# Patch embedding, attention, soft experts, selective scan and top-two expert layer

A Trainium2 kernel in raw Bass, and a series of changes to it. Each change is traced through the code, then its result is given.

The kernel runs a whole network tower in one block, with a separate program for each engine and semaphores as the only order between them. The tensor engine makes the products and transposes in eight PSUM banks, the scalar and vector engines move them out, apply functions and normalise, the Pool engine fills and adds, and the sync queue loads weights and moves rows. Most stages share one large SBUF tensor, `ar`, whose columns are cut into views that are reused as stages end. The vector engine orders its own dependent steps through `link`, which raises `dve_step` and waits for it. The 64 soft experts run as 16 quads in four rounds over a ring of four weight slots.

## The inputs

The reference program's inputs, by name, type and shape:

~~~text
x: float32 [16, 3, 96, 96]
L0_tok_W_proj: float32 [192, 768]
L0_tok_b_proj: float32 [192]
L0_attn_w_qkv: float32 [192, 576]
L0_attn_w_out: float32 [192, 192]
L0_attn_b_out: float32 [192]
L0_attn_ln_g: float32 [192]
L0_attn_ln_b: float32 [192]
L0_ffn_phi: float32 [192, 64, 1]
L0_ffn_scale: float32 [1]
L0_ffn_w1: float32 [64, 192, 768]
L0_ffn_b1: float32 [64, 768]
L0_ffn_w2: float32 [64, 768, 192]
L0_ffn_b2: float32 [64, 192]
L1_attn_in_proj_w: float32 [384, 192]
L1_attn_x_proj_w: float32 [44, 192]
L1_attn_dt_proj_w: float32 [192, 12]
L1_attn_dt_proj_b: float32 [192]
L1_attn_A_log: float32 [192, 16]
L1_attn_D_param: float32 [192]
L1_attn_out_proj_w: float32 [192, 384]
L1_attn_conv_x_w: float32 [192, 1, 4]
L1_attn_conv_z_w: float32 [192, 1, 4]
L1_ffn_ln_gamma: float32 [192]
L1_ffn_ln_beta: float32 [192]
L1_ffn_router_w: float32 [192, 8]
L1_ffn_w1: float32 [8, 192, 768]
L1_ffn_w2: float32 [8, 768, 192]
~~~

## The kernel

This version passes the check below. Parts that the changes do not touch are left out, as marked.

~~~python
import numpy as np
import concourse.bass as bass
from concourse import mybir
from contextlib import ExitStack
B, L, D = 16, 36, 192
T = B * L
PD = 768
H = D // 2
NH, HD = 12, 16
NE, FF = 64, 768
NS, DTR, TAPS = 16, 12, 4
NX, TOPK = 8, 2
LN_EPS = 1e-5
LOG1P_MAX = 0.125
LOG1P = (0.15590593948099316, -0.2454479896579373, 0.3331359025735257, -0.4999969678046037, 0.9999999925054689)
RSQRT_GUESS = float(0x5F3759DF)
PAIR = 2 * L
NT = T // PAIR
KP = PD // 128
QUAD = 4
NQ = NE // QUAD
RING = 4
ROUNDS = NQ // RING
NFT = 3
KF = FF // 128
HALF = B // 2
TH = HALF * L
CC = D // 64
XD = DTR + 2 * NS
NG = 4
TT = 5
TP = TT * 128
LAST = T - (TT - 1) * 128
C_ID, C_HEAD, C_VM, C_BM, C_IOTA = 0, 128, 134, 326, 328
C_W = 336
W_QKV, W_OUT, W_PHI, W_RT, W_PHIS = 0, 3 * D, 4 * D, 4 * D + NE, 4 * D + NE + NX
W_W = 4 * D + NE + NX
R_BP, R_LG, R_LB, R_FG, R_FB = range(5)
K_CX, K_CZ, K_D, K_DT, K_AL, K_SC = 0, 12, 24, 27, 30, 78
K_W = 79
S_IN, S_XP, S_DT, S_OUT = 0, 768, 1032, 1416
S_W = S_OUT + 2 * CC * D
def build_tower(nc, patches, w_patch, consts, half_w, rows, cols, b1t, b2n, scan_w, w1q, w2q, f1, f2, out):
    fp32 = mybir.dt.float32
    ALU = mybir.AluOpType
    ACT = mybir.ActivationFunctionType
    AX = mybir.AxisListType.X
    ds = bass.ds
    MULT, ADD, SUB, MAX = ALU.mult, ALU.add, ALU.subtract, ALU.max
    ctx = ExitStack()
    with ctx:
        def sb(name, shape, dt=fp32):
            return ctx.enter_context(nc.sbuf_tensor(name, shape, dt))
        def sem(name):
            return ctx.enter_context(nc.semaphore(name))
# ... lines 56 to 75 left out
        wpa = ring[3][:, KP * T:KP * (T + D)].rearrange("p (k d) -> p k d", k=KP)
        def view(first, end, pattern=None, rows_=128, **kw):
            v = ar[0:rows_, first:end]
            return v.rearrange(pattern, **kw) if pattern else v
        xn = view(0, 1536, "p (t d) -> p t d", rows_=PAIR, t=NT)
        ysn = view(0, 1536, "p (t d) -> p t d", t=NT)
        xT = view(1536, 2688, "p (k t) -> p k t", k=2)
        TQ = T + 28
        qT = view(2688, 2688 + 2 * TQ, "p (k t) -> p k t", k=2)
        kT = view(3896, 5048, "p (k t) -> p k t", rows_=H, k=2)
        kbd = view(5048, 5912, "p (g h t) -> p g h t", g=2, h=6)
        xR = [view(5912 + 432 * n, 6344 + 432 * n, "p (k b r l) -> p k b r l", k=2, b=2, r=3) for n in range(2)]
        prob = [view(6776 + 432 * n, 7208 + 432 * n, "p (h k) -> p h k", h=NH) for n in range(2)]
        pT = view(7640, 8152, "p (g t) -> p g t", g=4)
        vbd = [view(8152 + 384 * n, 8536 + 384 * n, "p (b d) -> p b d", b=2) for n in range(2)]
        osb = view(8920, 9112)
        oT = view(9112, 10264, "p (k t) -> p k t", k=2)
        XS = view(1536, 4608, "p (a c e b) -> p a c e b", a=NE // 2, c=3, e=2)
        Lc = view(4608, 5120, "p (t n) -> p t n", rows_=PAIR, t=NT)
        Ld = view(5120, 5696, "p (b m) -> p b m", rows_=NE, b=B)
        cbd = view(6464, 7488, "p (t b n) -> p t b n", rows_=PAIR, t=NT, b=2)
        dbd = view(8192, 9216, "p (t b n) -> p t b n", rows_=PAIR, t=NT, b=2)
        cT = view(9216, 9792, "p (t m) -> p t m", t=NT)
        XSq = [view(9792 + 192 * n, 9984 + 192 * n, "p (a c m) -> p a c m", a=2, c=3) for n in range(2)]
        hs = [view(7680 + 384 * n, 8064 + 384 * n) for n in range(2)]
        hb = view(8448, 8832, "p (t g b) -> p t g b", t=NFT, g=8)
        hg = view(8832, 9216, "p (t g b) -> p t g b", t=NFT, g=8)
        ysb = view(5696, 5696 + RING * D, "p (s d) -> p s d", s=RING)
        sw = ring[1][:, 0:S_W]
        w_in = sw[:, S_IN:S_IN + 768].rearrange("p (k c d) -> p k c d", k=2, c=2 * CC)
        w_xp = sw[:, S_XP:S_XP + 264].rearrange("p (c e) -> p c e", c=CC)
        w_dt = sw[0:2 * XD, S_DT:S_DT + 384].rearrange("p (c d) -> p c d", c=CC)
        w_so = sw[:, S_OUT:S_OUT + 2 * CC * D].rearrange("p (c d) -> p c d", c=2 * CC)
        o1 = [S_W]
        def slot1(n, p=128):
            o1[0] += n
            return ring[1][0:p, o1[0] - n:o1[0]]
        u = slot1(CC * TH).rearrange("p (c b l) -> p c b l", c=CC, b=HALF)
        du = slot1(CC * TH).rearrange("p (c t) -> p c t", c=CC)
        delta = slot1(CC * TH).rearrange("p (c t) -> p c t", c=CC)
# ... lines 116 to 126 left out
        GW = NG * TH
# ... lines 128 to 139 left out
        ps = [ctx.enter_context(nc.psum_tensor(f"ps{k}", [128, 512], fp32)) for k in range(8)]
# ... lines 141 to 168 left out
            "z_ready", "ybd_zero", "yb_ready", "so_done"))
        (hB_pad, tk_ready, tk_turned, tkT_ready, logit_done, rt_shift, rt_exp, up_done, silu_done, down_done,
         expert_added) = map(sem, (
            "hB_pad", "tk_ready", "tk_turned", "tkT_ready", "logit_done", "rt_shift", "rt_exp", "up_done", "silu_done",
            "down_done", "expert_added"))
        ys_dram = nc.dram_tensor("ys_dram", (NE, B, D), fp32, kind="Internal").ap()
        NUNIT = (NS // NG) * CC
        PADS = 8
        COMB = (0, 1, 4, 5)
        SO = (0, 1, 2, 6, 7)
        XS_BANKS = ((4, 5, 6), (7, 0, 1))
        XS_PARTS = ((0, 0, 128, 0, 0), (1, 0, 64, 128, 0), (1, 64, 64, 0, 1), (2, 0, 128, 64, 1))
        def slot_inputs(half, n):
            c, p0, m, _, e = XS_PARTS[n]
            bs = slice(half * HALF, (half + 1) * HALF)
            return (XS[p0:p0 + m, :, c, e, bs].rearrange("p a b -> p b a"), ps[XS_BANKS[half][c]][p0:p0 + m, half * 4 * NE:(half + 1) * 4 * NE].rearrange("p (b a) -> p b a", b=HALF))
        block = ctx.enter_context(nc.Block())
        @block.sync
        def _(sp_):
            for k in range(3):
                sp_.dma_start(wpa[:, 2 * k:2 * k + 2, :], w_patch[:, 2 * k:2 * k + 2, :]).then_inc(patch_loaded[k], 16)
                sp_.dma_start(pat[:, 2 * k:2 * k + 2, :], patches[:, 2 * k:2 * k + 2, :]).then_inc(patch_loaded[k], 16)
            sp_.dma_start(row[:, :, :], rows).then_inc(row_loaded, 16)
            sp_.dma_start(hw[:, :, :], half_w).then_inc(hw_loaded, 16)
            sp_.dma_start(col[:, :], cols).then_inc(col_loaded, 16)
            sp_.dma_start(b1[:, :, :, :], b1t).then_inc(bias_loaded, 16)
            sp_.dma_start(b2[:, :], b2n).then_inc(bias_loaded, 16)
            def load_quad(s, quad):
                sp_.dma_start(ring[s][:, 0:W1N], w1q[quad, :, :]).then_inc(w1_loaded[s], 16)
                sp_.dma_start(ring[s][:, W1N:2 * W1N], w2q[quad, :, :]).then_inc(w2_loaded[s], 16)
            def store_ys(s, quad):
                sp_.wait_ge(ys_ready, quad + 1)
                for q in range(QUAD):
                    p0 = 32 * q + B * (q % 2)
                    sp_.dma_start(ys_dram[ds(QUAD * quad + q, 1), :, :].rearrange("a b d -> (a b) d"), ysb[p0:p0 + B, s, :]).then_inc(ys_stored[s], 16)
            def load_ys(n0, n1):
                for s in range(RING):
                    sp_.wait_ge(ys_stored[s], 16 * n1 // RING)
                for odd in range(2):
                    sp_.dma_start(ysn[64 * odd + n0:64 * odd + n1, :, :], ys_dram[n0:n1, odd:B:2, :]).then_inc(ys_moved, 16)
# ... lines 209 to 231 left out
            for t in range(NT):
                a, end = PAIR * t, PAIR * (t + 1)
                while a < end:
                    m = min(end, (a // 128 + 1) * 128) - a
                    sp_.dma_start(hB[a % 128:a % 128 + m, a // 128, :], hA[a - PAIR * t:a - PAIR * t + m, t, :]).then_inc(resid_moved, 16)
                    a += m
                    n += 1
# ... lines 239 to 244 left out
            sp_.wait_ge(expert_added, TT * NX)
            sp_.dma_start(out[0:(TT - 1) * 128, :].rearrange("(t p) d -> p t d", p=128), hB[:, 0:TT - 1, :]).then_inc(out_stored, 16)
            sp_.dma_start(out[(TT - 1) * 128:T, :], hB[0:LAST, TT - 1, :]).then_inc(out_stored, 16)
            sp_.wait_ge(out_stored, 32)
        NMOVE = 0
# ... lines 250 to 254 left out
        YMOVE = 4
        @block.gpsimd
        def _(gp):
            gp.memset(ones[:, :], 1.0).then_inc(padded, 1)
            gp.wait_ge(padded, 1)
            for first, end, value in ((1536, 3896, 1.0), (9112, 10264, 1.0), (5048, 5912, 0.0), (5912, 6776, 1.0), (7640, 8152, 1.0), (8152, 8920, 0.0)):
                gp.memset(ar[96:128, first:end], value).then_inc(padded, 1)
            gp.wait_ge(padded, PADS - 1)
            gp.memset(qT[0:H, :, T:TQ], 0.0).then_inc(padded, 1)
# ... lines 264 to 266 left out
            def pool_link(ins):
                nonlocal steps
                ins.then_inc(pool_step, 1)
                steps += 1
                gp.wait_ge(pool_step, steps)
            def add_attention(g):
                two = slice(2 * g, 2 * g + 2)
                gp.wait_ge(an_ready, g + 1)
                pool_link(nc.gpsimd.tensor_tensor(xn[:, two, :], xn[:, two, :], row[0:PAIR, R_LG:R_LG + 1, :].to_broadcast([PAIR, 2, D]), MULT))
                pool_link(nc.gpsimd.tensor_tensor(xn[:, two, :], xn[:, two, :], row[0:PAIR, R_LB:R_LB + 1, :].to_broadcast([PAIR, 2, D]), ADD))
                nc.gpsimd.tensor_tensor(hA[:, two, :], hA[:, two, :], xn[:, two, :], ADD).then_inc(h1_ready, 1)
            gp.wait_ge(qk_saved, 8)
            for t in range(NT):
# ... lines 280 to 292 left out
            gp.wait_ge(h1_ready, 3)
            gp.memset(ar[:, 2688:4608], 0.0).then_inc(xs_zero, 1)
            gp.wait_ge(lc_done, 2)
            gp.memset(ar[:, 1536:2688], 0.0).then_inc(xs_zero, 1)
            gp.wait_ge(xs_ready, 8)
            gp.tensor_copy(XSq[0], XS[:, 0:2, :, :, :].rearrange("p a c e b -> p a c (e b)")).then_inc(xsq_ready, 1)
            gp.tensor_copy(XSq[1], XS[:, 2:4, :, :, :].rearrange("p a c e b -> p a c (e b)")).then_inc(xsq_ready, 1)
            with gp.Fori(0, (NQ - 2) // 2) as r:
                for s in range(2):
                    gp.wait_ge(h_done, 2 * r + s + 1)
                    gp.tensor_copy(XSq[s], XS[:, ds(4 * r + (4 + 2 * s), 2), :, :, :].rearrange("p a c e b -> p a c (e b)")).then_inc(xsq_ready, 1)
            gp.wait_ge(xsq_ready, NQ)
            gp.memset(ar[96:128, 1536:2688], 1.0).then_inc(xT_padded, 1)
            for n in range(2 * NS):
                if n in (0, 30):
                    gp.wait_ge(ys_done, NQ - 3 if n == 0 else NQ - 2)
                e = DTR + (n % 2) * NS + n // 2
                ins = nc.gpsimd.tensor_copy(sel[n].rearrange("p (b d) -> p b d", b=2), ident[0:2 * XD, e:XD + e + 1:XD].rearrange("p (b a) -> p b a", a=1).to_broadcast([2 * XD, 2, 64]))
            ins.then_inc(sel_ready, 1)
            gp.wait_ge(sel_ready, 1)
            gp.wait_ge(comb_done, 4)
            gp.memset(hB[LAST:128, TT - 1, :], 0.0).then_inc(hB_pad, 1)
            gp.wait_ge(hB_pad, 1)
            gp.memset(ybd[:, :, :], 0.0).then_inc(ybd_zero, 1)
# ... lines 317 to 333 left out
        def _(act):
            A = nc.scalar.activation
            act.dma_start(cst[:, :], consts).then_inc(cst_loaded, 16)
            def save_turned(n0, tiles):
                for t in tiles:
                    act.wait_ge(x_turned, n0 + t + 1)
                    A(xT[0:H, :, PAIR * t:PAIR * (t + 1)], ps[t][0:H, 0:2 * PAIR].rearrange("p (k t) -> p k t", k=2), ACT.Copy).then_inc(xT_ready, 1)
            def triple(t):
                if t >= 2:
                    act.wait_ge(v_done, t - 1)
                for k in range(2):
                    ins = A(xR[t % 2][0:H, k, :, :, :], xT[0:H, k, PAIR * t:PAIR * (t + 1)].rearrange("p (b a l) -> p b a l", b=2, a=1).to_broadcast([H, 2, 3, L]), ACT.Copy)
                ins.then_inc(xR_ready, 1)
            act.wait_ge(padded, PADS)
            for half in range(2):
                save_turned(0, range(4 * half, 4 * half + 4))
                for c in (0, 2):
                    n = 4 * half + c
                    act.wait_ge(qk_done, n + 1)
                    A((qT if c < 2 else kT)[0:H, c % 2, half * TH:(half + 1) * TH], ps[n][0:H, 0:TH], ACT.Copy).then_inc(qk_saved, 1)
            act.wait_ge(xT_ready, NT)
            triple(0)
            for i in range(NT + 2):
                if 1 <= i <= NT:
                    t = i - 1
                    act.wait_ge(p_turned, t + 1)
                    if t >= 1:
                        act.wait_ge(av_done, t)
                    A(pT[0:3 * L], ps[2][0:3 * L, :].rearrange("p (g t) -> p g t", g=4), ACT.Copy).then_inc(pT_ready, 1)
                if i + 1 < NT:
                    triple(i + 1)
                if i < NT:
                    act.wait_ge(shifted, i + 1)
                    A(prob[i % 2], prob[i % 2], ACT.Exp, scale=HD ** -0.5).then_inc(exp_done, 1)
                if 2 <= i < NT + 2:
                    t = i - 2
                    act.wait_ge(o_turned, t + 1)
                    A(oT[0:H, :, PAIR * t:PAIR * (t + 1)].rearrange("p k (b l) -> p k b l", b=2),
                      ps[5][0:H, 0:256].rearrange("p (k b l) -> p k b l", k=2, b=2)[:, :, :, 0:L], ACT.Copy).then_inc(oT_ready, 1)
            save_turned(NT, range(NT))
            for half in range(2):
                act.wait_ge(sm_shift, half + 1)
                bs = slice(half * HALF, (half + 1) * HALF)
                A(Ld[:, bs, :], Ld[:, bs, :], ACT.Exp).then_inc(sm_exp, 1)
            act.wait_ge(xs_zero, 2)
            for half in range(2):
                for n in (0, 1):
                    act.wait_ge(xs_done, 4 * half + n + 1)
                    dst, src = slot_inputs(half, n)
                    A(dst, src, ACT.Copy).then_inc(xs_ready, 1)
            act.wait_ge(sm_shift, 3)
            A(Lc, Lc, ACT.Exp).then_inc(sm_exp, 1)
            def hidden(r):
                for s in range(RING):
                    act.wait_ge(h_done, RING * r + s + 1)
                    A(hs[s % 2], ps[s % 2][:, 0:NFT * 128], ACT.Copy).then_inc(h_saved, 1)
                    act.wait_ge(b1_added, RING * r + s + 1)
                    A(hg, hb, ACT.Gelu).then_inc(gelu_done, 1)
            hidden(0)
            for n in range(2):
                act.wait_ge(c_turned, n + 1)
                A(cT[:, 4 * n:4 * n + 4, :], ps[6 + n][:, 0:4 * PAIR].rearrange("p (t m) -> p t m", t=4), ACT.Copy).then_inc(cT_ready, 1)
            with act.Fori(1, ROUNDS) as r:
                hidden(r)
            save_turned(2 * NT, range(NT))
            A(negA, col[:, K_AL:K_AL + CC * NS], ACT.Exp).then_inc(act_step, 1)
            for c in range(CC):
                act.wait_ge(in_done, CC + c + 1)
                A(zr[:, c, :, :], ps[CC + c][:, 0:TH].rearrange("p (b l) -> p b l", b=HALF), ACT.Copy).then_inc(z_saved, 1)
            for c in range(CC):
                act.wait_ge(conv_ready, c + 1)
                A(u[:, c, :, :], u[:, c, :, :], ACT.Silu).then_inc(u_ready, 1)
            act.wait_ge(xd_done, 1)
            A(xd, ps[6][0:2 * XD, 0:TH], ACT.Copy).then_inc(xd_saved, 1)
            act.wait_ge(sp_t, 1)
            A(sp[1], sp[0], ACT.Abs).then_inc(sp_act, 1)
            act.wait_ge(sp_act, 1)
            A(sp[1], sp[1], ACT.Exp, scale=-1.0).then_inc(sp_act, 1)
            act.wait_ge(sp_act, 2)
            A(delta, sp[1], ACT.Ln, bias=1.0).then_inc(sp_act, 1)
            bc = [0]
            def save_bc(upto):
                while bc[0] < upto:
                    n = bc[0]
                    act.wait_ge(bc_done, n + 1)
                    A((Bb if n % 2 == 0 else Cb)[:, n // 2, :], ps[6 + n % 2][:, 0:TH], ACT.Copy).then_inc(bc_saved, 1)
                    bc[0] += 1
            act.wait_ge(dA_zeroed, 2)
# ... lines 422 to 437 left out
            for half in range(2):
                p0 = 64 * half
                A(ybd[p0:p0 + 64, CC:2 * CC, half * TH:(half + 1) * TH], zc[p0:p0 + 64, :, :, :].rearrange("p c b l -> p c (b l)"), ACT.Silu).then_inc(z_ready, 1)
            for t in range(TT):
                act.wait_ge(tk_turned, t + 1)
                A(tkT[0:H, :, 128 * t:128 * (t + 1)], ps[t][0:H, 0:256].rearrange("p (k t) -> p k t", k=2), ACT.Copy).then_inc(tkT_ready, 1)
            act.wait_ge(rt_shift, 1)
            A(rt[1], rt[0], ACT.Exp).then_inc(rt_exp, 1)
            with act.Fori(0, NX // 2) as r:
                for s in range(2):
# ... lines 448 to 452 left out
        def _(dve):
            V = nc.vector
            chain = [0]
            def link(ins):
                ins.then_inc(dve_step, 1)
                chain[0] += 1
                dve.wait_ge(dve_step, chain[0])
            def rsqrt(p, n, first=0):
                z, t, y = (rs[k][0:p, first:first + n] for k in (0, 4, 3))
                link(V.tensor_scalar(y.bitcast(mybir.dt.int32), z.bitcast(mybir.dt.int32), -0.5, RSQRT_GUESS, MULT, ADD))
                for _ in range(3):
                    link(V.tensor_tensor(t, y, y, MULT))
                    link(V.scalar_tensor_tensor(out=t, in0=t, scalar=-0.5, in1=z, op0=MULT, op1=MULT))
                    link(V.scalar_tensor_tensor(out=y, in0=t, scalar=1.5, in1=y, op0=ADD, op1=MULT))
            def statistics(x, p, t0, n):
                for t in range(n):
                    ins = V.bn_stats(bn[0:p, t0 + t, :], x[:, t, :])
                link(ins)
                for t in range(n):
                    ins = V.bn_aggr(mv[0:p, t0 + t, :], bn[0:p, t0 + t, :])
                link(ins)
            def deviations(x, p, t0, n):
                statistics(x, p, t0, n)
                link(V.tensor_scalar(rs[0][0:p, t0:t0 + n], mv[0:p, t0:t0 + n, 1], LN_EPS, None, ADD))
                rsqrt(p, n, t0)
            def normalise(dst, x, p, t0, n):
                for t in range(n):
                    yield V.tensor_scalar(dst[:, t, :], x[:, t, :], mv[0:p, t0 + t, 0:1], rs[3][0:p, t0 + t:t0 + t + 1], SUB, MULT)
            def norm_in_halves(produce):
                n = NT // 2
                for half in range(2):
                    four = slice(half * n, (half + 1) * n)
                    produce(half)
                    deviations(hA[:, four, :], PAIR, half * n, n)
                    for ins in normalise(xn[:, four, :], hA[:, four, :], PAIR, half * n, n):
                        ins.then_inc(xn_ready, 1)
            def rowof(k, p, n):
                return row[0:p, k:k + 1, :].to_broadcast([p, n, D])
            dve.wait_ge(row_loaded, 16)
            def embedding(half):
                for t in range(4 * half, 4 * half + 4):
                    dve.wait_ge(embedded, t + 1)
                    ins = V.tensor_tensor(hA[:, t, :], ps[t][0:PAIR, 0:D], row[0:PAIR, R_BP, :], ADD)
                link(ins)
            norm_in_halves(embedding)
            dve.wait_ge(hw_loaded, 16)
            phi = hw[:, :, W_PHI:W_PHI + NE]
            V.tensor_tensor(phin[:, :, :], phi, phi, MULT).then_inc(phi_sq, 1)
            def unit_rows(t0, n):
                dve.wait_ge(h1_ready, min((t0 + n) // 2, 3))
                x = hA[:, t0:t0 + n, :]
                statistics(x, PAIR, t0, n)
                var, z = mv[0:PAIR, t0:t0 + n, 1], rs[0][0:PAIR, t0:t0 + n]
                link(V.tensor_scalar(z, var, LN_EPS, 1e-24, ADD, MULT))
                link(V.scalar_tensor_tensor(out=z, in0=var, scalar=float(D), in1=z, op0=MULT, op1=MAX))
                rsqrt(PAIR, n, t0)
                for ins in normalise(xn[:, t0:t0 + n, :], x, PAIR, t0, n):
                    ins.then_inc(xn_ready, 1)
            dve.wait_ge(padded, PADS)
            for half in range(2):
                for c in (1, 3):
                    n = 4 * half + c
                    dve.wait_ge(qk_done, n + 1)
                    V.tensor_copy((qT if c < 2 else kT)[0:H, c % 2, half * TH:(half + 1) * TH], ps[n][0:H, 0:TH]).then_inc(qk_saved, 1)
            for i in range(NT + 3):
                if i < NT:
                    dve.wait_ge(v_done, i + 1)
                    if i >= 2:
                        dve.wait_ge(av_done, i - 1)
                    V.tensor_tensor(vbd[i % 2][0:3 * L], ps[3][0:3 * L, 0:2 * D].rearrange("p (b d) -> p b d", b=2),
                                    cst[0:3 * L, C_VM:C_VM + D].rearrange("p (a d) -> p a d", a=1).to_broadcast([3 * L, 2, D]), MULT).then_inc(vbd_ready, 1)
                    dve.wait_ge(scores_done, i + 1)
                    s3 = ps[i % 2][:, 0:NH * L].rearrange("p (h k) -> p h k", h=NH)
                    link(V.tensor_reduce(mxs[:, 0, :], s3, AX, MAX))
                    if i >= 2:
                        dve.wait_ge(p_turned, i - 1)
                    V.tensor_tensor(prob[i % 2], s3, mxs[:, 0, :].rearrange("p (h a) -> p h a", a=1).to_broadcast([128, NH, L]), SUB).then_inc(shifted, 1)
                if i == 1:
                    dve.wait_ge(phi_sum, 1)
# ... lines 532 to 534 left out
                    link(V.tensor_scalar(rs[3][:, 0:NE], rs[3][:, 0:NE], col[:, K_SC:K_SC + 1], None, MULT))
                    V.tensor_tensor(phin[:, :, :], phi, rs[3][:, 0:NE].rearrange("p (a n) -> p a n", a=1).to_broadcast([128, 2, NE]), MULT).then_inc(phi_ready, 1)
                g = (i - 4) // 2
                if 1 <= i <= NT:
# ... lines 539 to 543 left out
                                    mxs[:, 2 + t % 2, :].rearrange("p (h a) -> p h a", a=1).to_broadcast([128, NH, HD]), MULT).then_inc(o_ready, 1)
                if i >= 4 and i % 2 == 0:
                    dve.wait_ge(y_done, 2 * g + 2)
                    y2 = ps[6 + g % 2][0:PAIR, 0:2 * D].rearrange("p (t d) -> p t d", t=2)
                    deviations(y2, PAIR, 2 * g, 2)
                    for ins in normalise(xn[:, 2 * g:2 * g + 2, :], y2, PAIR, 2 * g, 2):
                        pass
                    ins.then_inc(an_ready, 1)
                if i < NT:
                    dve.wait_ge(exp_done, i + 1)
                    link(V.tensor_reduce(mxs[:, 1, :], prob[i % 2], AX, ADD))
                    link(V.reciprocal(mxs[:, 2 + i % 2, :], mxs[:, 1, :]))
                if i >= 7 and i % 2 == 1:
                    unit_rows(i - 7, 2)
            two = slice(NT - 2, NT)
            dve.wait_ge(an_ready, NT // 2)
            link(V.tensor_tensor(xn[:, two, :], xn[:, two, :], rowof(R_LG, PAIR, 2), MULT))
            link(V.tensor_tensor(xn[:, two, :], xn[:, two, :], rowof(R_LB, PAIR, 2), ADD))
            link(V.tensor_tensor(hA[:, two, :], hA[:, two, :], xn[:, two, :], ADD))
            unit_rows(NT // 2, NT // 2)
            mxd, smd = rs[0][0:NE, 0:B], rs[1][0:NE, 0:B]
            def dispatch_shift(half):
                dve.wait_ge(ld_done, half + 1)
                bs = slice(half * HALF, (half + 1) * HALF)
                l3 = ps[half][0:NE, 0:TH].rearrange("p (b m) -> p b m", b=HALF)
                link(V.tensor_reduce(mxd[:, bs], l3, AX, MAX))
                V.tensor_tensor(Ld[:, bs, :], l3, mxd[:, bs].rearrange("p (b a) -> p b a", a=1).to_broadcast([NE, HALF, L]), SUB).then_inc(sm_shift, 1)
            def dispatch_divide(half):
                dve.wait_ge(sm_exp, half + 1)
                bs = slice(half * HALF, (half + 1) * HALF)
                link(V.tensor_reduce(smd[:, bs], Ld[:, bs, :], AX, ADD))
                link(V.reciprocal(smd[:, bs], smd[:, bs]))
                V.tensor_tensor(Ld[:, bs, :], Ld[:, bs, :], smd[:, bs].rearrange("p (b a) -> p b a", a=1).to_broadcast([NE, HALF, L]), MULT).then_inc(d_ready, 1)
            def dispatch_save(half):
                dve.wait_ge(d_turned, half + 1)
                ts = slice(4 * half, 4 * half + 4)
                for b in range(2):
                    ins = V.tensor_scalar(dbd[:, ts, b, :], ps[3][0:PAIR, 4 * half * NE:4 * (half + 1) * NE].rearrange("p (t n) -> p t n", t=4), cst[0:PAIR, C_BM + b:C_BM + b + 1], None, MULT)
                ins.then_inc(dbd_ready, 1)
# ... lines 583 to 591 left out
            link(V.tensor_reduce(mxc, l3, AX, MAX))
            V.tensor_tensor(Lc, l3, mxc.rearrange("p (t a) -> p t a", a=1).to_broadcast([PAIR, NT, NE]), SUB).then_inc(sm_shift, 1)
            dve.wait_ge(xs_zero, 2)
            for half in range(2):
                for n in (2, 3):
                    dve.wait_ge(xs_done, 4 * half + n + 1)
                    dst, src = slot_inputs(half, n)
                    V.tensor_copy(dst, src).then_inc(xs_ready, 1)
            dve.wait_ge(sm_exp, 3)
            link(V.tensor_reduce(smc, Lc, AX, ADD))
            link(V.reciprocal(smc, smc))
# ... lines 603 to 607 left out
            def quad_steps(r):
                for s in range(RING):
                    dve.wait_ge(h_turned, RING * r + s + 1)
                    V.tensor_tensor(hb.rearrange("p t g b -> p (t g) b"), ps[2 + s % 2][:, 0:NFT * 128].rearrange("p (g b) -> p g b", b=B),
                                    b1[:, ds(RING * r + s, 1), :, :].rearrange("p a t g -> p (a t g)").rearrange("p (g a) -> p g a", a=1).to_broadcast([128, NFT * 8, B]), ADD).then_inc(b1_added, 1)
                    dve.wait_ge(ys_done, RING * r + s + 1)
                    if not (isinstance(r, int) and r == 0):
                        dve.wait_ge(ys_stored[s], 16 * QUAD * r)
                    V.tensor_copy(ysb[:, s, :], ps[4 + s % 2][:, 0:D]).then_inc(ys_ready, 1)
# ... lines 617 to 619 left out
            def combined(half):
                for k in range(2 * half, 2 * half + 2):
                    dve.wait_ge(comb_done, k + 1)
                    ins = V.tensor_tensor(hA[:, 2 * k:2 * k + 2, :], ps[COMB[k]][0:PAIR, 0:2 * D].rearrange("p (t d) -> p t d", t=2), hA[:, 2 * k:2 * k + 2, :], ADD)
                ins.then_inc(hA_ready, 1)
                dve.wait_ge(hA_ready, half + 1)
            norm_in_halves(combined)
            dve.wait_ge(act_step, 1)
            V.tensor_scalar(negA, negA, -1.0, None, MULT).then_inc(negA_ready, 1)
            for c in range(CC):
                dve.wait_ge(in_done, c + 1)
# ... lines 631 to 634 left out
                link(V.scalar_tensor_tensor(out=u[:, c, :, 0:L - 1], in0=src[:, :, 1:L], scalar=w[2], in1=u[:, c, :, 0:L - 1], op0=MULT, op1=ADD))
                V.scalar_tensor_tensor(out=u[:, c, :, 0:L - 2], in0=src[:, :, 2:L], scalar=w[3], in1=u[:, c, :, 0:L - 2], op0=MULT, op1=ADD).then_inc(conv_ready, 1)
            for c in range(CC):
                dve.wait_ge(dt_done, c + 1)
# ... lines 639 to 647 left out
            link(V.copy_predicated(delta, du.bitcast(mybir.dt.uint32), sp[2]))
            V.scalar_tensor_tensor(out=delta, in0=sp[0], scalar=0.0, in1=delta, op0=MAX, op1=ADD).then_inc(delta_ready, 1)
            dve.wait_ge(delta_ready, 1)
            dve.wait_ge(u_ready, CC)
# ... lines 652 to 661 left out
                V.tensor_tensor(hC[k % 2], hst[k % 2], Cb[:, NG * g:NG * (g + 1), :].rearrange("p n t -> p (n t)"), MULT).then_inc(hC_ready, 1)
            dve.wait_ge(ybd_zero, 1)
            for c in range(CC):
                dve.wait_ge(h_used, NUNIT - CC + c + 1)
                for half in range(2):
                    p0 = 64 * half
                    ins = V.scalar_tensor_tensor(out=ybd[p0:p0 + 64, c, half * TH:(half + 1) * TH], in0=u[p0:p0 + 64, c, :, :].rearrange("p b l -> p (b l)"),
                                                 scalar=col[p0:p0 + 64, K_D + c:K_D + c + 1], in1=ps[3 + c][p0:p0 + 64, 0:TH], op0=MULT, op1=ADD)
                ins.then_inc(yb_ready, 1)
            dve.wait_ge(resid_moved, 16 * NMOVE)
            dve.wait_ge(hB_pad, 1)
            for t in range(TT):
                dve.wait_ge(so_done, t + 1)
                ins = V.tensor_tensor(hB[:, t, :], ps[SO[t]][:, 0:D], hB[:, t, :], ADD)
            link(ins)
            statistics(hB, 128, 0, TT)
            var, z, r = mv[:, 0:TT, 1], rs[0][:, 0:TT], rs[4][:, 0:TT]
            link(V.tensor_scalar(z, var, LN_EPS, None, ADD))
            link(V.reciprocal(r, z))
            link(V.tensor_tensor(r, r, var, MULT))
            link(V.tensor_scalar(rs[0][:, TT:2 * TT], r, LN_EPS, None, ADD))
            rsqrt(128, 2 * TT)
            for ins in normalise(tk, hB, 128, 0, TT):
                pass
            link(ins)
            link(V.tensor_tensor(hB, hB, tk, ADD))
            for t in range(TT):
                ins = V.tensor_scalar(tk[:, t, :], tk[:, t, :], rs[3][:, TT + t:TT + t + 1], None, MULT)
            link(ins)
            link(V.tensor_tensor(tk, tk, rowof(R_FG, 128, TT), MULT))
            V.tensor_tensor(tk, tk, rowof(R_FB, 128, TT), ADD).then_inc(tk_ready, 1)
            dve.wait_ge(logit_done, 1)
            lg = ps[5][:, 0:TT * NX].rearrange("p (t e) -> p t e", t=TT)
            m5, s5 = mxs[:, 0, 0:TT], mxs[:, 1, 0:TT]
            def wide(x, n=NX):
                return x.rearrange("p (t a) -> p t a", a=1).to_broadcast([128, TT, n])
            link(V.tensor_reduce(m5, lg, AX, MAX))
            V.tensor_tensor(rt[0], lg, wide(m5), SUB).then_inc(rt_shift, 1)
            dve.wait_ge(rt_exp, 1)
            link(V.tensor_reduce(s5, rt[1], AX, ADD))
# ... lines 702 to 728 left out
        def _(pe):
# ... lines 730 to 737 left out
            def turn_tokens(n0, tiles=range(NT)):
                for t in tiles:
                    pe.wait_ge(xn_ready, n0 + t + 1)
                    for k in range(2):
                        ins = tr(ps[t][0:H, k * PAIR:(k + 1) * PAIR], xn[:, t, k * H:(k + 1) * H], ident[0:PAIR, 0:PAIR])
                    ins.then_inc(x_turned, 1)
# ... lines 744 to 758 left out
            for i in range(NT + 3):
                if i >= 3:
# ... lines 761 to 764 left out
                    if t >= 4 and t % 2 == 0:
                        pe.wait_ge(an_ready, t // 2 - 1)
                    for k in range(2):
                        ins = mm(ps[6 + t // 2 % 2][0:PAIR, t % 2 * D:(t % 2 + 1) * D], oT[:, k, PAIR * t:PAIR * (t + 1)], hw[:, k, W_OUT:W_OUT + D], start=(k == 0), stop=(k == 1))
# ... lines 769 to 812 left out
            def slot_logits(half):
                turn_tokens(NT, range(4 * half, 4 * half + 4))
                pe.wait_ge(xT_ready, NT + 4 * half + 4)
                for k in range(2):
                    ins = mm(ps[half][0:NE, 0:TH], phin[:, k, :], xT[:, k, half * TH:(half + 1) * TH], start=(k == 0), stop=(k == 1))
                ins.then_inc(ld_done, 1)
            def token_logits(half):
                for t in range(4 * half, 4 * half + 4):
                    for k in range(2):
                        ins = mm(ps[2][0:PAIR, t * NE:(t + 1) * NE], xT[:, k, PAIR * t:PAIR * (t + 1)], phin[:, k, :], start=(k == 0), stop=(k == 1))
                ins.then_inc(lc_done, 1)
            def turn_dispatch(half):
                pe.wait_ge(d_ready, half + 1)
                for t in range(4 * half, 4 * half + 4):
                    ins = tr(ps[3][0:PAIR, t * NE:(t + 1) * NE], Ld[:, 2 * t:2 * t + 2, :].rearrange("p b m -> p (b m)"), ident[0:NE, 0:NE])
                ins.then_inc(d_turned, 1)
            def dispatch(half):
                pe.wait_ge(dbd_ready, half + 1)
                for c, p0, m, d0, e in XS_PARTS:
                    for t in range(4 * half, 4 * half + 4):
                        ins = mm(ps[XS_BANKS[half][c]][p0:p0 + m, t * NE:(t + 1) * NE], xn[:, t, d0:d0 + m], dbd[:, t, :, e:NE:2], start=True, stop=True)
                    ins.then_inc(xs_done, 1)
            slot_logits(0)
            token_logits(0)
# ... lines 837 to 841 left out
            dispatch(1)
            pe.wait_ge(sm_shift, 3)
            pe.wait_ge(xs_ready, 8)
            def experts(r):
                for s in range(RING):
# ... lines 847 to 869 left out
            for t in range(NT):
                ins = tr(ps[6 + t // 4][:, (t % 4) * PAIR:(t % 4 + 1) * PAIR], cbd[:, t, :, :].rearrange("p b n -> p (b n)"), ident[0:PAIR, 0:PAIR])
                if t % 4 == 3:
                    ins.then_inc(c_turned, 1)
            with pe.Fori(1, ROUNDS) as r:
                experts(r)
            pe.wait_ge(cT_ready, 2)
            pe.wait_ge(ys_moved, 16 * YMOVE)
            for t in range(NT):
# ... lines 879 to 899 left out
            def spread(n):
                if n == 0:
                    pe.wait_ge(sel_ready, 1)
                if n >= 2:
                    pe.wait_ge(bc_saved, n - 1)
                mm(ps[6 + n % 2][:, 0:TH], sel[n], xd, start=True, stop=True).then_inc(bc_done, 1)
# ... lines 906 to 945 left out
            def up(s, rnd, e):
                pe.wait_ge(f1_loaded[s], 16 * rnd + 16)
                for n in range(12):
                    f, half = n // 2, n % 2
                    if not (isinstance(e, int) and e == 0 and n < 3):
                        pe.wait_ge(silu_done, 12 * e + (n - 2))
                    for k in range(2):
                        ins = mm(ps[n % 3][:, 0:TH], f1s[s][:, k, f * 128:(f + 1) * 128], tkT[:, k, half * TH:(half + 1) * TH], start=(k == 0), stop=(k == 1))
                    ins.then_inc(up_done, 1)
# ... lines 955 to 976 left out
def layouts(x, L0_tok_W_proj, L0_tok_b_proj, L0_attn_w_qkv, L0_attn_w_out, L0_attn_b_out, L0_attn_ln_g, L0_attn_ln_b,
# ... lines 978 to 981 left out
    C = np.ascontiguousarray
    def halves(w, row=None):
        out = np.zeros((128, 2, w.shape[1]), f4)
        out[0:H] = w.reshape(2, H, -1).transpose(1, 0, 2)
        if row is not None:
            out[H, 1] = row
        return out
# ... lines 989 to 999 left out
    def by_channel(w):
        w = w.reshape(CC, 64, -1).transpose(1, 0, 2).reshape(64, -1)
        return np.concatenate([w, w])
# ... lines 1003 to 1023 left out
def kernel(**inputs):
    import concourse.bacc as bacc
    from concourse.bass_utils import run_bass_kernel_spmd
    nc = bacc.Bacc("TRN2", target_bir_lowering=False, num_devices=1)
    arrays = layouts(**{k: np.asarray(v) for k, v in inputs.items()})
    names = {k: f"in_{k}_dram" for k in arrays}
    args = {k: nc.dram_tensor(names[k], a.shape, mybir.dt.from_np(a.dtype), kind="ExternalInput").ap() for k, a in arrays.items()}
    out = nc.dram_tensor("out_dram", (T, D), mybir.dt.float32, kind="ExternalOutput").ap()
    build_tower(nc, out=out, **args)
    r = run_bass_kernel_spmd(nc, [{names[k]: a for k, a in arrays.items()}], core_ids=[0])
    return r.results[0]["out_dram"].reshape(B, L, D)
~~~

## The check

Each version is built for the chip and then run in the instruction-level simulator with its race detector on. The run must end, and the outputs must be finite and agree with the reference within bounds. A version can fail by a data race (a PSUM bank conflict among them), a semaphore race, a deadlock, NaN or inf, wrong values, a read of memory that it has not written, or a refusal by the build. The simulator fills memory that was never written with NaN and refuses most reads of bytes that still belong to an earlier tile.

## Change 1, to the kernel above

~~~diff
--- before.py
+++ after.py
@@ -556,7 +556,6 @@
                 if i >= 7 and i % 2 == 1:
                     unit_rows(i - 7, 2)
             two = slice(NT - 2, NT)
-            dve.wait_ge(an_ready, NT // 2)
             link(V.tensor_tensor(xn[:, two, :], xn[:, two, :], rowof(R_LG, PAIR, 2), MULT))
             link(V.tensor_tensor(xn[:, two, :], xn[:, two, :], rowof(R_LB, PAIR, 2), ADD))
             link(V.tensor_tensor(hA[:, two, :], hA[:, two, :], xn[:, two, :], ADD))
~~~

The change removes the vector engine's wait on `an_ready` between the attention loop and the scale, shift and residual addition of the last two token tiles. Two things are to be checked: whether the first multiply of `xn[:, two, :]` starts only after the last `normalise` writes to those tiles have landed, and whether the waits on `an_ready` in `add_attention` and on the tensor engine still get their counts.

The attention loop runs `i` from 0 to 10. At `i` equal to 10, `g` is 3, and `deviations(y2, PAIR, 2 * g, 2)` ends in a linked step of `rsqrt`. `normalise` then writes tiles 6 and 7 of `xn` by two instructions without `link`; the second only carries `ins.then_inc(an_ready, 1)`. At this trip `if i < NT:` and `if i >= 7 and i % 2 == 1:` are false, so the multiply over `xn[:, two, :]`, which is tiles 6 and 7, is issued next.

The Trainium skill's page "VectorE: DVE Perf Modes" states that the flush between vector instructions does not make a same-engine read-after-write safe. The last count this engine has waited for belongs to `rsqrt`, ahead of both writes. The multiply therefore reads both tiles with nothing ordering it behind them.

`an_ready` is still raised four times. `add_attention` asks for `g + 1`, and the tensor engine asks for `t // 2 - 1`, which is 1 and 2. Those counts arrive. The unordered read of `xn` is a data race.

Verdict: it fails with a data race.

Result: the version failed with a data race.

~~~text
RaceCondition: Single-core race (core 0)
READ(ar) without proper synchronization with prior op WRITE(ar) which is DVE instruction #223, but this READ is only synchronized with DVE instructions through #222.
Prior Instruction I-1434 : DVE TensorScalarPtr wait:S[dve_step]>=144 out=[dt.float32@ar_set+1152:[[10264, 72], [1, 192]]] in=[dt.float32@ps7_set:[[512, 72], [1, 192]], dt.float32@mv_set+12:[[16, 72], [1, 1]], dt.float32@rs3_set+6:[[64, 72], [1, 1]]] op0=AluOpType.subtract reverse0=False op1=AluOpType.mult reverse1=False apply_transpose=False is_tensor_scalar_addr=False is_scalar_tensor_tensor=False is_tensor_tensor_scan=False negate_second_output=False 
[cut]
~~~

## Change 2, to the kernel above

~~~diff
--- before.py
+++ after.py
@@ -475,9 +475,18 @@
                 statistics(x, p, t0, n)
                 link(V.tensor_scalar(rs[0][0:p, t0:t0 + n], mv[0:p, t0:t0 + n, 1], LN_EPS, None, ADD))
                 rsqrt(p, n, t0)
-            def normalise(dst, x, p, t0, n):
+            def deviations_twice(x, p, t0, n, first, scale, op, value):
+                statistics(x, p, t0, n)
+                var, z, r = mv[0:p, t0:t0 + n, 1], rs[0][0:p, first:first + n], rs[4][0:p, first:first + n]
+                link(V.tensor_scalar(z, var, LN_EPS, None, ADD))
+                link(V.reciprocal(r, z))
+                link(V.scalar_tensor_tensor(out=r, in0=r, scalar=scale, in1=var, op0=MULT, op1=MULT))
+                link(V.tensor_scalar(rs[0][0:p, first + n:first + 2 * n], r, value, None, op))
+                rsqrt(p, 2 * n, first)
+            def normalise(dst, x, p, t0, n, first=None):
+                first = t0 if first is None else first
                 for t in range(n):
-                    yield V.tensor_scalar(dst[:, t, :], x[:, t, :], mv[0:p, t0 + t, 0:1], rs[3][0:p, t0 + t:t0 + t + 1], SUB, MULT)
+                    yield V.tensor_scalar(dst[:, t, :], x[:, t, :], mv[0:p, t0 + t, 0:1], rs[3][0:p, first + t:first + t + 1], SUB, MULT)
             def norm_in_halves(produce):
                 n = NT // 2
                 for half in range(2):
@@ -500,13 +509,11 @@
             V.tensor_tensor(phin[:, :, :], phi, phi, MULT).then_inc(phi_sq, 1)
             def unit_rows(t0, n):
                 dve.wait_ge(h1_ready, min((t0 + n) // 2, 3))
-                x = hA[:, t0:t0 + n, :]
-                statistics(x, PAIR, t0, n)
-                var, z = mv[0:PAIR, t0:t0 + n, 1], rs[0][0:PAIR, t0:t0 + n]
-                link(V.tensor_scalar(z, var, LN_EPS, 1e-24, ADD, MULT))
-                link(V.scalar_tensor_tensor(out=z, in0=var, scalar=float(D), in1=z, op0=MULT, op1=MAX))
-                rsqrt(PAIR, n, t0)
-                for ins in normalise(xn[:, t0:t0 + n, :], x, PAIR, t0, n):
+                first = NT + 2 * t0
+                deviations_twice(hA[:, t0:t0 + n, :], PAIR, t0, n, first, float(D), MAX, 1e-24)
+                both = rs[3][0:PAIR, first:first + n]
+                link(V.tensor_tensor(both, rs[3][0:PAIR, first + n:first + 2 * n], both, MULT))
+                for ins in normalise(xn[:, t0:t0 + n, :], hA[:, t0:t0 + n, :], PAIR, t0, n, first=first):
                     ins.then_inc(xn_ready, 1)
             dve.wait_ge(padded, PADS)
             for half in range(2):
@@ -674,13 +681,7 @@
                 dve.wait_ge(so_done, t + 1)
                 ins = V.tensor_tensor(hB[:, t, :], ps[SO[t]][:, 0:D], hB[:, t, :], ADD)
             link(ins)
-            statistics(hB, 128, 0, TT)
-            var, z, r = mv[:, 0:TT, 1], rs[0][:, 0:TT], rs[4][:, 0:TT]
-            link(V.tensor_scalar(z, var, LN_EPS, None, ADD))
-            link(V.reciprocal(r, z))
-            link(V.tensor_tensor(r, r, var, MULT))
-            link(V.tensor_scalar(rs[0][:, TT:2 * TT], r, LN_EPS, None, ADD))
-            rsqrt(128, 2 * TT)
+            deviations_twice(hB, 128, 0, TT, 0, 1.0, ADD, LN_EPS)
             for ins in normalise(tk, hB, 128, 0, TT):
                 pass
             link(ins)
~~~

The change adds `deviations_twice`, used in `unit_rows` and for the final normalisation, and gives `normalise` a separate first column for its scale. Two things are to be checked: whether the product of the two reciprocal roots in `unit_rows` equals the scale it replaces, and whether the columns of `rs` from `first` to `first + 2 * n` fit and hold no value still needed.

The removed steps formed `z` as the larger of 192 times `var` and 1e-24 times (`var` + `LN_EPS`), and scaled by one over its root. `deviations_twice` puts `var` + `LN_EPS` in the first `n` columns and the larger of 192 `var` / (`var` + `LN_EPS`) and 1e-24 in the next `n`. The product under the two roots is again the larger of 192 `var` and 1e-24 times (`var` + `LN_EPS`). Every step that writes `rs`, including the product into `both`, goes through `link`, so each of these results has landed before it is read.

`first = NT + 2 * t0` gives columns 8 to 12, 12 to 16 and 16 to 24 for the three calls. `rsqrt` slices the same columns of `rs[0]`, `rs[4]` and `rs[3]`, and the scaling of `phi` at `i == 1` uses 64 columns of `rs[3]`, so 24 fit there, and in `rs[0]` and `rs[4]` if they are as wide; their widths are not printed. The attention's `deviations` keeps to columns 0 to 8, and `mxd` is written after the last linked step. The final call uses columns 0 to 10 with scale 1.0 and `LN_EPS` added, the sequence it replaces.

Verdict: it passes the check.

Result: the version passed the check.

## Change 3, on top of change 2

~~~diff
--- before.py
+++ after.py
@@ -681,7 +681,13 @@
                 dve.wait_ge(so_done, t + 1)
                 ins = V.tensor_tensor(hB[:, t, :], ps[SO[t]][:, 0:D], hB[:, t, :], ADD)
             link(ins)
-            deviations_twice(hB, 128, 0, TT, 0, 1.0, ADD, LN_EPS)
+            statistics(hB, 128, 0, TT)
+            var, z, r = mv[:, 0:TT, 1], rs[0][:, 0:TT], rs[4][:, 0:TT]
+            link(V.tensor_scalar(z, var, LN_EPS, None, ADD))
+            link(V.reciprocal(r, z))
+            link(V.tensor_tensor(r, r, var, MULT))
+            link(V.tensor_scalar(rs[0][:, TT:2 * TT], r, LN_EPS, None, ADD))
+            rsqrt(128, 2 * TT)
             for ins in normalise(tk, hB, 128, 0, TT):
                 pass
             link(ins)
~~~

The change replaces the `deviations_twice` call on `hB` with the written-out sequence of statistics, reciprocal, product and `rsqrt`. Two things are to be checked: whether the written-out steps leave the same two sets of values in columns 0 to `2 * TT` of `rs[3]`, and whether `normalise`, called without `first`, and the later multiply of `tk` read the columns meant for them.

`statistics(hB, 128, 0, TT)` leaves five means and variances in `mv`. The next linked steps put `var` + `LN_EPS` in columns 0 to 5 of `rs[0]`, its reciprocal in `rs[4]`, that reciprocal times `var` in the same place, and the product plus `LN_EPS` in columns 5 to 10 of `rs[0]`. The call it replaces did the same with `scale` 1.0, `op` `ADD` and `value` `LN_EPS`, and a factor of 1.0 alters nothing. `rsqrt(128, 2 * TT)` has `first` 0 and covers all ten columns, so `rs[3]` receives the same two sets. Each step waits on `dve_step` before the next reads its result, and `rs[4]` is used as scratch only after the product has been consumed.

`normalise(tk, hB, 128, 0, TT)` finds `first` None and takes `t0`, which is 0. Its scales are columns 0 to 5 of `rs[3]`, the reciprocal roots of `var` + `LN_EPS`, beside means 0 to 5 of `mv`. The later multiply of `tk` takes `rs[3][:, TT + t:TT + t + 1]`, columns 5 to 10, the second set. Both readers follow the last linked step of `rsqrt`.

Verdict: it passes the check.

Result: the version passed the check.
